# A change to a kernel

A Trainium2 kernel in raw Bass. Each change is traced through the code before it is run; then its result is given, and at the end why.

## The inputs

From the reference program:

~~~python
kernel_name = 'mk_xattn_ffn_d4_seqx_r8_81a8c9'
~~~

The reference program's inputs, by name, type and shape:

~~~text
x: float32 [8, 128, 512]
ctx_4096: float32 [8, 128, 512]
itok_BxS2_0_2047: int32 [8, 128]
mask_1x1xSxS2_ff0: float32 [1, 1, 128, 128]
L0_xattn_Wq: float32 [512, 512]
L0_xattn_Wk: float32 [512, 128]
L0_xattn_Wv: float32 [512, 128]
L0_xattn_Wo: float32 [512, 512]
L0_ffn_gate_t: int32 [1792, 512]
L0_ffn_up_t: int32 [1792, 512]
L0_ffn_down_t: int32 [512, 1792]
L0_ffn_gate_s: float32 [1792]
L0_ffn_up_s: float32 [1792]
L0_ffn_down_s: float32 [512]
L1_xattn_Wq: float32 [512, 4096]
L1_xattn_Wk: float32 [512, 1024]
L1_xattn_Wv: float32 [512, 1024]
L1_xattn_Wo: float32 [4096, 512]
L1_xattn_q_norm_w: float32 [128]
L1_xattn_k_norm_w: float32 [128]
L1_ffn_router_w: float32 [8, 512]
L1_ffn_router_b: float32 [8]
L1_ffn_A: float32 [8, 16, 512]
L1_ffn_Bm: float32 [8, 512, 16]
L2_xattn_Wq: float32 [512, 512]
L2_xattn_Wk: float32 [512, 128]
L2_xattn_Wv: float32 [512, 128]
L2_xattn_Wo: float32 [512, 512]
L2_ffn_W_gate: float32 [512, 8]
L2_ffn_b_gate: float32 [8]
L2_ffn_W_e: float32 [8, 512, 512]
L2_ffn_b_e: float32 [8, 512]
L3_xattn_q_proj_w: float32 [4096, 512]
L3_xattn_k_proj_w: float32 [1024, 512]
L3_xattn_v_proj_w: float32 [1024, 512]
L3_xattn_o_proj_w: float32 [512, 4096]
L3_xattn_q_norm_w: float32 [128]
L3_xattn_k_norm_w: float32 [128]
L3_ffn_base_w: float32 [512, 512]
L3_ffn_base_b: float32 [512]
L3_ffn_A: float32 [64, 512]
L3_ffn_B: float32 [16, 512, 64]
L3_ffn_router_w: float32 [16, 512]
~~~

## The kernel

This version passes the check below. Parts that the changes do not touch are left out, as marked.

~~~python
from contextlib import ExitStack
import numpy as np
import concourse.bass as bass
from concourse import mybir
F32 = mybir.dt.float32
F16 = mybir.dt.float16
BF16 = mybir.dt.bfloat16
I32 = mybir.dt.int32
U32 = mybir.dt.uint32
ALU = mybir.AluOpType
ACT = mybir.ActivationFunctionType
AXX = mybir.AxisListType.X
P = 128
B = 8
S = 128
# ... lines 16 to 19 left out
HPG = 4
ND = 16
# ... lines 22 to 29 left out
UNSCALE = 1.0 / WSCALE
QKV = DC * (HPG * P) + DC * 2 * P
WOUT = HPG * D
MAX_SCALE = 64.0
# ... lines 34 to 42 left out
for _name, _n in (("ident", P), ("max_head", HPG), ("iota", 16), ("gate_s", FC), ("up_s", FC),
# ... lines 44 to 48 left out
def weight_items():
    items, qkv, out = [], 0, 0
    def a(name, i, n, scaled=True):
        nonlocal qkv
        items.append((name, i, n, "qkv", qkv, scaled))
        qkv += 1
    def o(name, i, n, scaled=True):
        nonlocal out
        items.append((name, i, n, "out", out, scaled))
# ... lines 58 to 79 left out
        a("w_ffn2", e, 2048)
    a("w_qkv3", 0, QKV)
    for g in range(1, G):
        a("w_qkv3", g, QKV)
        o("w_out3", g, WOUT)
    a("w_ffn3a", 0, 2048 + 320)
    o("w_ffn3b", 0, 2048)
    a("w_ffn3b", 1, 2048)
    return items
ITEMS = weight_items()
NUMBER = {(name, i): k for k, (name, i, *_rest) in enumerate(ITEMS)}
PIECES = 4
# ... lines 92 to 98 stand in the diff
def piece_of(k, p):
    w = ITEMS[k][2] // PIECES
    return slice(p * w, (p + 1) * w)
CTX_AT = {0: (1,), 3: (2,), 4: (3,), 6: (4, 5), 7: (6, 7)}
# ... lines 103 to 109 stand in the diff
def ffn0_pieces(v):
    j, q = divmod(v, 4)
    if j + 1 < FP:
        k = NUMBER["w_ffn0", j + 1]
        if q < 2:
            return [(k, 2 * q), (k, 2 * q + 1)]
        return [(NUMBER["w_ffn0d", j], p) for p in range(PIECES)] if q == 2 else []
    if q == 0:
        return [(NUMBER["w_ffn0d", j], p) for p in range(PIECES)]
    return [(NUMBER["w_qkv1", 0], 2 * q - 2), (NUMBER["w_qkv1", 0], 2 * q - 1)] if q < 3 else []
def ffn2_tile(r):
    return (r // B, r % B) if r < 6 * B else (6 + r % 2, (r - 6 * B) // 2)
# ... lines 122 to 147 left out
TILES, LATE = (2, 1), (0, 1)
# ... lines 149 to 157 left out
NARROW_LOADS = [{b: NUMBER[item] + 2 for item, b in t.items()} for t in (
# ... lines 159 to 173 left out
def build(nc, ins, out):
    ctx = ExitStack()
    with ctx:
        def sb(name, shape, dt):
            return ctx.enter_context(nc.sbuf_tensor(name, [P] + shape, dt))
# ... lines 179 to 217 left out
        w_comb = sb("w_comb", [2], F32)
        masked = sb("masked", [HPG * S], F32)
        bd_hi, bd_lo = sb("bd_hi", [2, 4 * HPG * S], F16), sb("bd_lo", [2, 4 * HPG * S], F16)
        qh_hi, qh_lo = bd_hi, bd_lo
        ctx_raw = [expert_b[:, 2 * h:2 * h + 2, :] for h in range(4)]
        rope_ab = sb("rope_ab", [2, D], F32)
        rope_flat = rope_ab[:, :, :].rearrange("p a b -> p (a b)")
        rope_a, rope_b = rope_ab[:, 0, :], rope_ab[:, 1, :]
        ropek_a, ropek_b = sb("ropek_a", [P], F32), sb("ropek_b", [P], F32)
        posf = sb("posf", [B], F32)
        angle, turns, red = (sb(n, [B, 2, 8], F32) for n in ("angle", "turns", "red"))
# ... lines 229 to 235 stand in the diff
        max_parts = sb("max_parts", [4 * P], F16)
        max_slots = max_parts[:, :].rearrange("p (c s m j h t) -> p s j t m c h", s=4, m=2, j=2, h=HPG, t=2)[:, 3, 0]
        bd_flat = bd_lo[:, :, :].rearrange("p a b -> p (a b)")
        q_home = [bd_hi[:, 0, :], bd_hi[:, 1, :], bd_flat[:, 2048:4096]]
        k_home = [bd_flat[:, 0:1024], bd_flat[:, 1024:2048], kT[:, :, :].rearrange("p a b -> p (a b)")]
        def qst(b):
            return q_home[b % 3]
        def kst(b):
            return k_home[b % 3].rearrange("p (c m t) -> p c m t", c=4, m=2)
        def max_rows(b):
            return q_home[b % 3][96:128, :].rearrange("p (c h t) -> p h c t", c=4, h=HPG)
        q_parts = hid_flat[:, :].bitcast(F16)
        p16 = hid_flat[:, :].bitcast(F16)
        def p_part(part, h, tiles):
            at = part * tiles * HPG * S
            return p16[:, at:at + tiles * HPG * S].rearrange("p (j h t) -> p j h t", j=tiles, h=HPG)[:, :, h, :]
        def p_turned_slot(s, tiles):
            return 0 if tiles == 2 else s % 2 * 2 * HPG * S
        def p_turned_part(s, part, j, tiles):
            at = p_turned_slot(s, tiles) + (part * tiles + j) * HPG * S
            return pT_flat[:, at:at + HPG * S]
# ... lines 257 to 288 left out
        def q_bank(p):
            return bank[S0 if p in (1, 3) else Q]
# ... lines 291 to 298 left out
        bank = [ctx.enter_context(nc.psum_tensor(f"bank{i}", [P, 512], F32)) for i in range(8)]
        Q, KV, S0, S1, PT0, PT1, O, Y = range(8)
        def ln_bank(n, b):
            return bank[(O, Y, S1)[b % 3] if n == 0 else (Q, KV, S0)[b % 3] if n in (1, 5) and b < 6 else 4 + b % 4]
        def ln_slot(n, b):
            return (xn_slot if n in (1, 3, 4, 5, 7) or n == 0 and b < 2 else flow_slot)[b % 4]
        def gate_unit(v):
            j, ch, hf = v // 4, v // 2 % 2, v % 2
            return (j, hf, ch) if j in (0, FP - 1) else (j, ch, hf)
        def down_bank(r):
            return bank[DOWN_BANK[DOWN_LATE.index(r)] if r in DOWN_LATE else 4 + r % 4]
        def s_bank(b, g):
            return bank[(S0, KV, PT0, PT1)[g % 4] if b == 0 else (S0, KV if g < 4 else Q)[g % 2]]
        def o_bank(t):
            return bank[(S1, O, Y)[t % 3]]
        def halves16(q):
            return bank[q][:, :].bitcast(F16)
        def c(name):
            a, b = COLS[name]
            return const[:, a:b]
        ident = c("ident")
        def landed(k, p):
            src = raw[:, k % 2, 0:ITEMS[k][2]]
            if not ITEMS[k][5] and ITEMS[k][0] != "w_ffn0d":
                src = src.bitcast(I32)
            return src[:, piece_of(k, p)], WSCALE if ITEMS[k][5] else 1.0
# ... lines 325 to 350 left out
        (nb_projq, nb_proj, nb_maxT, nb_oT, nb_out) = (
            sem("nb_" + n) for n in ("projq", "proj", "maxT", "oT", "outp"))
# ... lines 353 to 356 left out
        (nb_vlo, nb_rope_q, nb_rope_k, nb_qlo, nb_klo, nb_max_hi, nb_max_lo, nb_max_rows, nb_inv, nb_on, nb_olo,
         nb_y, ng_max) = (
            sem(n) for n in ("nb_vlo", "nb_rope_q", "nb_rope_k", "nb_qlo", "nb_klo", "nb_max_hi", "nb_max_lo",
                             "nb_max_rows", "nb_inv", "nb_on", "nb_olo", "nb_y", "ng_max"))
        nb_max_rows_act, k_zero = sem("nb_max_rows_act"), sem("k_zero")
# ... lines 362 to 374 left out
        def _(sp):
# ... lines 376 to 400 left out
            def turn_probs(n, s):
# ... lines 402 to 405 left out
                at = p_turned_slot(s, TILES[n])
                sp.wait_ge(w_phi, U + 1)
                sp.dma_start_transpose(pT_flat[:, at:at + runs * S].rearrange("p (r t) -> p r t", r=runs),
                                       p16[:, 0:runs * S]).then_inc(w_turned_hi, 16)
                at += runs * S
                sp.wait_ge(w_plo, U + 1)
                sp.dma_start_transpose(pT_flat[:, at:at + runs * S].rearrange("p (r t) -> p r t", r=runs),
                                       p16[:, runs * S:2 * runs * S]).then_inc(w_turned, 16)
            def turn_narrow(n, b):
# ... lines 415 to 419 left out
                sp.wait_ge(nb_qparts if n == 0 else nb_qlo, b + 1)
# ... lines 421 to 468 left out
        def _(pool):
            def ones(n):
# ... lines 471 to 474 left out
                for m in range(2):
                    op = pool.memset(k_part_slots[:, 3, m], MAX_SCALE)
# ... lines 477 to 483 left out
            def ctx_low(b):
                pool.wait_ge(ctx_hi_split, b + 1)
                pool.tensor_tensor(ctxT_lo[:, :, b * S:(b + 1) * S], expert_b[:, b, :].rearrange("p (c t) -> p c t", c=DC),
                                   ctxT_hi[:, :, b * S:(b + 1) * S], ALU.subtract).then_inc(ctx_split, 1)
            def roped_q(b):
                pool.wait_ge(nb_rope_q, b + 1)
                if b:
                    pool.wait_ge(nb_qparts, b)
                pool.tensor_tensor(qn[:, :], rope_a, rope_b, ALU.add).then_inc(nb_qn, 1)
            def roped_k(b):
                pool.wait_ge(nb_rope_k, b + 1)
                if b:
                    pool.wait_ge(nb_kparts, b)
                pool.tensor_tensor(kn[:, 0:P], ropek_a[:, :], ropek_b[:, :], ALU.add).then_inc(nb_kn, 1)
            def q_lo(b):
                pool.wait_ge(nb_qhi, b + 1)
                pool.tensor_tensor(q_part_slots[:, 1], qn[:, :].rearrange("p (m c d) -> p m c d", m=2, d=ND),
                                   q_part_slots[:, 0], ALU.subtract).then_inc(nb_qparts, 1)
            def k_lo(b):
# ... lines 503 to 508 stand in the diff
                if j >= 4:
                    pool.wait_ge(ng_attn, J - 3)
                p32, hi, lo = p_ring(j)
                pool.tensor_tensor(lo, p32, hi, ALU.subtract).then_inc(ng_plo, 1)
            def narrow(n, rope):
                if rope:
                    roped_q(0)
                    roped_k(0)
                    q_lo(0)
                    k_lo(0)
                for j in range(-G, UNITS):
                    b, g = divmod(j, G)
                    f, p = b + 1, b + 2
                    if rope and b == -1 and g in CTX_AT:
                        for t in CTX_AT[g]:
                            ctx_low(t)
                    if j >= 0:
                        probs_lo(n, j)
                    if rope and g == 2 and p < B:
# ... lines 528 to 533 stand in the diff
                        k_lo(p)
            ones(0)
            zeros(0)
            pool.memset(max_parts[:, :], 0.0)
            pool.wait_ge(raw_loaded[0], 16)
            src, scale = landed(0, 1)
            hi, lo = split_to(0, 1)
            scaled = rope_flat[:, 0:QKV // PIECES]
            pool.tensor_scalar(scaled, src, scale, 1.0, ALU.mult, ALU.mult).then_inc(first_scaled, 1)
            pool.wait_ge(first_scaled, 1)
            pool.wait_ge(hi_split, 2)
            pool.tensor_tensor(lo, scaled, hi, ALU.subtract).then_inc(first_low, 1)
            ctx_low(0)
            pool.wait_ge(const_loaded, 16)
            pool.tensor_copy(ident_16[:, :], ident)
# ... lines 549 to 553 left out
            pool.tensor_tensor(wgate2_lo[:, :], wgate2[:, :], wgate2_hi[:, :], ALU.subtract).then_inc(wgate2_split, 1)
# ... lines 555 to 562 left out
        def _(pe):
# ... lines 564 to 601 left out
            def narrow(n, name, filler):
# ... lines 603 to 607 left out
                def proj_q(b, chunks):
                    if chunks[0] == 0:
                        pe.wait_ge(ln_lo, 2 * n * 2 * B + b + 1)
                        if b:
                            pe.wait_ge(nb_rope_q if n == 0 else nb_qlo, b)
                        if b >= 3:
                            pe.wait_ge(ng_max, (n * B + b - 1) * G)
                    mm = passes(bank[Q][:, :], [(xnT_hi[:, k, tok(b)], xnT_lo[:, k, tok(b)], wqh[:, k, :], wql[:, k, :])
# ... lines 616 to 618 left out
                def proj_kv(b, chunks=(0, 1, 2, 3)):
                    if n == 0 and chunks[0] == 0:
                        pe.wait_ge(ctx_split, b + 1)
                    if b and chunks[0] == 0:
                        pe.wait_ge(ng_max, (n * B + b - 1) * G + (6 if b == 1 else 4))
                        pe.wait_ge(nb_vlo, n * B + b)
                        if n == 1:
                            pe.wait_ge(nb_klo, b)
                    mm = passes(bank[KV][:, 0:256], [(ctxT_hi[:, k, tok(b)], ctxT_lo[:, k, tok(b)], wkh[:, k, :],
                                                      wkl[:, k, :]) for k in chunks], start=chunks[0] == 0,
                                stop=chunks[-1] == 3)
                    if chunks[-1] == 3:
                        mm.then_inc(nb_proj, 1)
                    if b == B - 1 and chunks[-1] == 3:
                        pe.wait_ge(nb_proj, (n + 1) * B)
                        pe.sem_inc(qkv_used, 1)
                def scores(b, e):
                    BB = n * B + b
                    J = BB * G + e
                    if e == 0:
# ... lines 639 to 641 left out
                        if b:
                            pe.wait_ge(nb_max_rows, BB)
                            pe.wait_ge(nb_max_rows_act, BB)
                    if n == 1 and b == 0 and e == 2:
                        pe.wait_ge(ln_lo, 4 * n * B + 6)
                    if b == 0 and e >= 4:
                        pe.wait_ge(ng_max, J - 3)
                    elif b:
                        pe.wait_ge(ng_max, J - 1)
                    if 1 <= b < B - 1 and e == 5:
                        pe.wait_ge(nb_rope_q if n == 0 else nb_qlo, b + 2)
                    ch, two = divmod(e, 2)
                    for i in range(2):
                        at = (ch * HPG + 2 * two + i) * P
                        mm = pe.matmul(s_bank(b, e)[:, i * 256:(i + 1) * 256], qst(b)[:, at:at + P],
                                       kst(b)[:, ch].rearrange("p m t -> p (m t)"), start=True, stop=True)
# ... lines 658 to 669 stand in the diff
                    if g == 0:
                        pe.wait_ge(nb_max_rows, n * B + b + 1)
                        pe.wait_ge(nb_max_rows_act, n * B + b + 1)
                    if j >= 2:
                        pe.wait_ge(ng_exp, n * UNITS + j - 1)
                    m, ch = divmod(g, 4)
                    pe.matmul(bank[PT0 + j % 2][:, :], kst(b)[:, ch, m, :], qst(b)[:, ch * 512:(ch + 1) * 512],
                              start=True, stop=True).then_inc(ng_turned, 1)
                def attend(j):
                    b, g = divmod(j, G)
                    BB = n * B + b
                    pe.wait_ge(ng_plo, n * UNITS + j + 1)
# ... lines 682 to 692 left out
                    for h in range(HPG):
                        at = (g % 4 * HPG + h) * (ND + 1)
                        mm = passes(o_bank(2 * b + g // 4)[:, at:at + ND + 1],
# ... lines 696 to 717 left out
                def early(b):
# ... lines 719 to 722 left out
                    if b == 5 and n == 1:
                        proj_kv(0)
                if n == 0:
# ... lines 726 to 730 left out
                    proj_kv(0)
                else:
                    normed(4, early)
                for j in range(-G, UNITS + 4):
# ... lines 735 to 739 left out
                        for e in scores_at(f, g)[:1]:
                            scores(f, e)
                    if 2 <= j <= UNITS + 1:
                        attend(j - 2)
                    if g in PROJ_Q_AT and p < B:
                        proj_q(p, PROJ_Q_AT[g])
                    if n == 0 and b == -1 and g in (1, 3, 4):
                        for t in {1: (2, 3), 3: (4, 5), 4: (6, 7)}[g]:
                            turn_tile(0, t)
                    if f < B:
                        for e in scores_at(f, g)[1:]:
# ... lines 751 to 758 stand in the diff
                        out_proj(b - 1, OUT_PROJ_AT[g])
                    if b == B - 1 and g >= 3:
                        turn_tile(4 * n + 1, g - 3)
                    if b == B and g < 3:
                        filler(g)
                    if g == 3 and b == B:
                        out_proj(b - 1, (0, 1, 2, 3))
            def gate_up(v, parts=(0, 1)):
                j, ch, hf = gate_unit(v)
                slot = ITEMS[NUMBER["w_ffn0", j]][4] % 2
                if v % 4 == 0 and parts[0] == 0:
# ... lines 770 to 772 left out
                for part in parts:
                    a = part * 1024 + ch * 512
# ... lines 775 to 789 left out
            def ffn0():
                def down_proj(j, b):
# ... lines 792 to 805 left out
                    mm = passes(down_bank(r)[:, :],
                                [(hid_hi[:, j % 2, ch, tok(b)], hid_lo[:, j % 2, ch, tok(b)],
                                  wo_hi[:, slot, ch * 512:(ch + 1) * 512],
                                  wo_lo[:, slot, ch * 512:(ch + 1) * 512]) for ch in range(2)])
# ... lines 810 to 847 left out
            def wide(n, ln, name, tiles):
                par_a, par_o = ITEMS[NUMBER["w_qkv" + name, 0]][4] % 2, ITEMS[NUMBER["w_out" + name, 0]][4] % 2
                width = tiles * S
                def scores(U, s):
# ... lines 852 to 855 left out
                    for h in range(HPG):
                        bk, at = divmod(h * width, 512)
                        q = slice(h * 512 + b * S, h * 512 + (b + 1) * S)
                        mm = passes(bank[S0 + bk][:, at:at + width],
# ... lines 860 to 1001 left out
            def turn_mixed(n, b, chunks):
# ... lines 1003 to 1005 left out
                for k in range(chunks):
                    at = bank[b % 2 if n == 0 else k // 4]
                    mm = pe.transpose(at[:, k % 4 * P:(k % 4 + 1) * P], mixed[:, b % 2, k * P:(k + 1) * P], ident)
# ... lines 1009 to 1136 left out
        def _(act):
            def high(k, p):
# ... lines 1139 to 1146 left out
                src, scale = landed(k, p)
                act.activation(split_to(k, p)[0], src, ACT.Copy, scale=scale).then_inc(hi_split, 1)
            def inverse_roots(n, g):
# ... lines 1150 to 1153 left out
                act.activation(ln_r0[:, lo:hi], ln_log[:, lo:hi], ACT.Exp, scale=-0.5).then_inc(ln_act, 1)
            def tile_high(n, b):
                act.wait_ge(ln_T, n * B + b + 1)
                act.activation(xnT_hi[:, :, b * S:(b + 1) * S],
                               ln_bank(n, b)[:, :].rearrange("p (c t) -> p c t", c=DC), ACT.Copy).then_inc(ln_hi, 1)
            def flow_norm(n, g):
                lo, hi = LN_GROUPS[n][g]
                act.wait_ge(ln_shift, flow_link(n, g) + 1)
                for b in range(lo, hi):
                    if b >= 4:
                        act.wait_ge(ln_T, n * B + b - 3)
                    act.activation(flow_slot[b % 4], x[:, b, :], ACT.Identity, bias=ln_b[:, b:b + 1],
                                   scale=ln_r[:, b:b + 1]).then_inc(ln_norm, 1)
# ... lines 1167 to 1172 left out
            def ctx_high(b):
                act.wait_ge(ctx_loaded[b // 2], 16)
                act.activation(ctxT_hi[:, :, b * S:(b + 1) * S], expert_b[:, b, :].rearrange("p (c t) -> p c t", c=DC),
                               ACT.Copy).then_inc(ctx_hi_split, 1)
            def narrow(n, rope):
                def q_part(b):
# ... lines 1179 to 1181 left out
                    if rope:
                        act.wait_ge(nb_qn, b + 1)
                        src, scale = qn[:, :], 1.0
                    else:
                        act.wait_ge(nb_projq, BB + 1)
                        src, scale = bank[Q][:, :], 0.25 * UNSCALE
                    for slot in (0, 2):
                        op = act.activation(q_part_slots[:, slot], src.rearrange("p (m c d) -> p m c d", m=2, d=ND), ACT.Copy,
                                            scale=scale)
                    op.then_inc(nb_qhi, 1)
                def k_part(b):
                    BB = n * B + b
                    if b:
                        act.wait_ge(nb_kturned, 16 * BB)
                    else:
                        act.wait_ge(nb_kzero, n + 1)
                    if rope:
                        act.wait_ge(nb_kn, b + 1)
                        src, scale = kn[:, 0:P], 1.0
                    else:
                        src, scale = bank[KV][:, 0:P], UNSCALE
                    for slot in (0, 1):
                        op = act.activation(k_part_slots[:, slot], src.rearrange("p (m c d) -> p m c d", m=2, d=ND), ACT.Copy,
                                            scale=scale)
                    op.then_inc(nb_khi, 1)
                def v_part(b):
                    BB = n * B + b
                    act.wait_ge(nb_proj, BB + 1)
                    if rope:
                        act.wait_ge(nb_rope_k, b + 1)
                    if b >= 4:
                        act.wait_ge(ng_attn, (BB - 3) * G)
                    act.activation(vn_hi[:, b % 4, :, 0:ND], bank[KV][:, P:2 * P].rearrange("p (g d) -> p g d", d=ND), ACT.Copy,
# ... lines 1215 to 1224 stand in the diff
                    if J == 0:
                        act.wait_ge(ln_T, B)
                    if j >= 4:
                        act.wait_ge(ng_plo, J - 3)
                        act.wait_ge(ng_attn, J - 3)
                    p32, hi, lo = p_ring(j)
                    act.activation(p32, bank[PT0 + j % 2][:, :], ACT.Exp)
                    act.activation(hi, bank[PT0 + j % 2][:, :], ACT.Exp).then_inc(ng_exp, 1)
                def out_hi(b):
                    act.wait_ge(nb_oT, n * B + b + 1)
                    if b:
                        act.wait_ge(nb_out, n * B + b)
                    act.activation(oT_hi[:, :], o_bank(2 * b + 1)[:, :], ACT.Copy).then_inc(nb_ohi, 1)
                q_part(0)
                v_part(0)
                k_part(0)
# ... lines 1241 to 1243 left out
                for j in range(-G, UNITS + 4):
                    b, g = divmod(j, G)
                    f, p = b + 1, b + 2
                    if n == 0 and b == -1:
# ... lines 1248 to 1255 left out
                        if g == 2:
                            flow_norm(0, 3)
                        if g == 3:
                            tile_high(0, 4)
                            tile_high(0, 5)
                            ctx_high(2)
                            ctx_high(3)
                        if g == 5:
                            tile_high(0, 6)
                            tile_high(0, 7)
                            for t in range(4, B):
# ... lines 1267 to 1279 stand in the diff
                        q_part(p)
                    ln = 4 * n + 1
                    if b == B - 1:
                        if g == 1:
                            inverse_roots(ln, 0)
                        if g >= 3:
                            tile_high(ln, g - 3)
                        if g == 4:
                            inverse_roots(ln, 1)
                    if b == B and g == 0:
                        tile_high(ln, 5)
                    if b == B and g == 1:
                        inverse_roots(ln, 2)
                    for k, pc in narrow_pieces(n, j):
                        high(k, pc)
# ... lines 1295 to 1300 left out
            def gate(v):
                j, ch, hf = gate_unit(v)
# ... lines 1303 to 1305 left out
                cc = 2 * j + ch
                act.activation(silu[:, v % 2, :], bank[2 * (v % 2)][:, :], ACT.Silu,
                               scale=c("gate_s")[:, cc:cc + 1]).then_inc(f0_silu, 1)
# ... lines 1309 to 1318 left out
            def wide(n, tiles):
                width = tiles * S
                nr = 4 + tiles
                def queries(p):
# ... lines 1323 to 1325 left out
                    act.activation(squares[:, 0:512], q_bank(p)[:, :], ACT.Square, scale=UNSCALE)
                    act.activation(sq_hi, q_bank(p)[:, :], ACT.Square, scale=UNSCALE).then_inc(w_sqq, 1)
                    act.activation(qh_hi[:, p // 4 % 2, p % 4 * 512:(p % 4 + 1) * 512], q_bank(p)[:, :], ACT.Copy,
                                   scale=w_comb[:, n:n + 1]).then_inc(w_qhi, 1)
                def root(chain, lo, hi):
                    act.activation(rms_log[:, lo:hi], rms_a[:, lo:hi], ACT.Ln).then_inc(w_log, 1)
                    act.wait_ge(w_log, n * CHAINS + chain)
                    act.activation(rms_r0[:, lo:hi], rms_log[:, lo:hi], ACT.Exp, scale=-0.5).then_inc(w_rms0, 1)
# ... lines 1334 to 1336 left out
                def keys_hi(u, chain):
# ... lines 1338 to 1341 left out
                    for j in range(tiles):
                        op = act.activation(k16[:, u % 2, j * P:(j + 1) * P], kv_bank(u)[:, 2 * j * P:(2 * j + 1) * P], ACT.Copy,
                                            scale=rms_r[:, (u - 2) % 8, 4 + j:5 + j])
                    op.then_inc(w_khi, 1)
                def keys_of(u):
# ... lines 1347 to 1350 left out
                    act.activation(v_hi[:, u % 4, 0:width].rearrange("p (j s) -> p j s", j=tiles), kv[:, :, P:2 * P],
                                   ACT.Copy, scale=UNSCALE).then_inc(w_vhi, 1)
# ... lines 1353 to 1384 left out
                def step(s):
# ... lines 1386 to 1389 left out
                    def soft():
                        if s < UNITS:
# ... lines 1392 to 1394 left out
                            for h in range(HPG):
                                bk, at = divmod(h * width, 512)
                                if tiles == 2:
                                    src, scale = bank[S0 + bk][:, at:at + width], rms_r[:, ring + h, s % 4:s % 4 + 1]
                                else:
                                    src, scale = masked[:, h * S:(h + 1) * S], 1.0
                                op = act.activation(probs[:, par, h * width:(h + 1) * width], src, ACT.Exp,
                                                    bias=negmax[:, par, h:h + 1], scale=scale, accum_out=total[:, par, h:h + 1])
# ... lines 1403 to 1410 left out
                    def roots():
                        if has_k or has_q:
# ... lines 1413 to 1419 left out
                            act.activation(rms_r0[:, lo:hi], rms_log[:, lo:hi], ACT.Exp, scale=-0.5).then_inc(w_rms0, 1)
                    def out_hi():
                        if 1 <= s - LATE[n] <= UNITS:
# ... lines 1423 to 1425 left out
                            act.activation(oT_hi[:, :], bank[O][:, :], ACT.Copy).then_inc(w_ohi, 1)
                    def probs_hi():
                        if s < UNITS:
# ... lines 1429 to 1431 left out
                            for h in range(HPG):
                                pr = probs[:, par, h * width:(h + 1) * width].rearrange("p (j t) -> p j t", j=tiles)
                                op = act.activation(p_part(0, h, tiles), pr, ACT.Copy, scale=inv_total[:, par, h:h + 1])
# ... lines 1435 to 1462 left out
            def router(n, E, low, soft):
                if n == 2:
                    for q in range(2):
                        act.wait_ge(rt_done, B + q + 2)
                        act.activation(down[:, 4 * q:4 * q + 4, 0:low], quad(q)[:, :, E:E + low], ACT.Copy,
                                       scale=0.5 * UNSCALE).then_inc(rt_copy, 1)
                elif low:
                    for b in range(B):
                        act.wait_ge(rt_done, n * B + b + 1)
                        act.activation(down[:, b, 0:low], bank[b][:, E:E + low], ACT.Copy, scale=0.5 * UNSCALE).then_inc(rt_copy, 1)
# ... lines 1473 to 1475 left out
            def mix(n, chunks):
                for b in range(B):
# ... lines 1478 to 1480 left out
                    for k in range(0, chunks, 4):
                        w = min(4, chunks - k) * P
                        src = bank[b % 2 if n == 0 else k // 4]
                        op = act.activation(mixT(n, b)[0][:, k * P:k * P + w], src[:, 0:w], ACT.Copy)
                    op.then_inc(mx_hi, 1)
            def ffn2():
                def relu(r):
# ... lines 1488 to 1493 left out
                    act.activation(hid[:, r % 2, :], ytmp[:, r % 2, :], ACT.Relu, scale=route[:, b, e:e + 1]).then_inc(e_relu, 1)
# ... lines 1495 to 1532 left out
        def _(dve):
            def low(k, p):
                dve.wait_ge(hi_split, PIECES * k + p + 1)
                src, scale = landed(k, p)
                hi, lo = split_to(k, p)
                op = dve.scalar_tensor_tensor(lo, src, scale, hi, ALU.mult, ALU.subtract)
                if p == PIECES - 1:
                    op.then_inc(split_done, 1)
            def scale_down(j):
                k = NUMBER["w_ffn0d", j]
                dve.wait_ge(raw_loaded[k % 2], 16 * (k // 2 + 1))
                src = raw[:, k % 2, 0:1024].rearrange("p (c n) -> p c n", c=2)
                dve.scalar_tensor_tensor(src, src.bitcast(I32), WSCALE, c("down_s").unsqueeze(1).broadcast_to([P, 2, D]),
                                         ALU.mult, ALU.mult).then_inc(down_scaled, 1)
            def newton(x_, r0, t, r, done, at):
                dve.tensor_tensor(t, r0, r0, ALU.mult).then_inc(done, 1)
                dve.wait_ge(done, at + 1)
                dve.scalar_tensor_tensor(t, t, -0.5, x_, ALU.mult, ALU.mult).then_inc(done, 1)
                dve.wait_ge(done, at + 2)
# ... lines 1552 to 1574 left out
            def norm_tile(n, b):
# ... lines 1576 to 1581 left out
                dve.tensor_scalar(slot, x[:, b, :], mv[:, b, 0:1], ln_r[:, b:b + 1], ALU.subtract,
# ... lines 1583 to 1587 left out
            def low_part(n, b):
                dve.wait_ge(ln_hi, n * B + b + 1)
                dve.tensor_tensor(xnT_lo[:, :, b * S:(b + 1) * S], ln_bank(n, b)[:, :].rearrange("p (c t) -> p c t", c=DC),
                                  xnT_hi[:, :, b * S:(b + 1) * S], ALU.subtract).then_inc(ln_lo, 1)
# ... lines 1592 to 1638 left out
            def narrow(n, rope):
                def heads(ap, h):
                    return ap.rearrange("p (h d) -> p h d", h=h)
                def q_part(b):
                    BB = n * B + b
                    if rope:
# ... lines 1645 to 1648 left out
                        products(heads(bank[Q][:, :], 32), heads(rope_a, 32), heads(rope_b, 32), cs, sn, 32, nb_rope_q)
                    else:
                        dve.wait_ge(nb_qhi, BB + 1)
                        for m in range(2):
                            op = dve.scalar_tensor_tensor(q_part_slots[:, 1, m], heads(bank[Q][:, m * 256:(m + 1) * 256], 16),
                                                          0.25 * UNSCALE, q_part_slots[:, 0, m], ALU.mult, ALU.subtract)
                        op.then_inc(nb_qlo, 1)
# ... lines 1656 to 1667 left out
                def kv_low(b):
                    BB = n * B + b
                    dve.wait_ge(nb_vhi, BB + 1)
                    if not rope:
                        dve.wait_ge(nb_khi, BB + 1)
                    dve.scalar_tensor_tensor(vn_lo[:, b % 4, :, 0:ND], heads(bank[KV][:, P:2 * P], G), UNSCALE,
                                             vn_hi[:, b % 4, :, 0:ND], ALU.mult, ALU.subtract).then_inc(nb_vlo, 1)
                    if not rope:
                        for m in range(2):
                            op = dve.scalar_tensor_tensor(k_part_slots[:, 2, m], heads(bank[KV][:, m * 64:(m + 1) * 64], 4), UNSCALE,
                                                          k_part_slots[:, 0, m], ALU.mult, ALU.subtract)
                        op.then_inc(nb_klo, 1)
# ... lines 1680 to 1709 stand in the diff
                    BB = n * B + b
                    t = 2 * BB + half
                    dve.wait_ge(ng_attn, BB * G + 4 * half + 4)
                    o = o_bank(2 * b + half)[:, 0:16 * (ND + 1)].rearrange("p (h d) -> p h d", h=16)
                    dve.reciprocal(inv_total_n[:, half, :], o[:, :, ND]).then_inc(nb_inv, 1)
                    dve.wait_ge(nb_inv, t + 1)
                    if BB:
                        dve.wait_ge(nb_oT, BB)
                    dve.tensor_tensor(heads(on[:, half * 256:(half + 1) * 256], 16), o[:, :, 0:ND],
                                      inv_total_n[:, half, :].unsqueeze(2).broadcast_to([P, 16, ND]), ALU.mult).then_inc(nb_on, 1)
                def out_lo(b):
                    dve.wait_ge(nb_ohi, n * B + b + 1)
                    dve.tensor_tensor(oT_lo[:, :], o_bank(2 * b + 1)[:, :], oT_hi[:, :], ALU.subtract).then_inc(nb_olo, 1)
# ... lines 1723 to 1729 left out
                if rope:
# ... lines 1731 to 1738 left out
                kv_low(0)
                for j in range(-G, UNITS + 5):
# ... lines 1741 to 1743 left out
                        tile_stats(6, x_loaded[3], 16)
                        tile_stats(7, x_loaded[3], 16)
                        variances(0, 3)
                        flow_roots(0, 2)
                    if g == 0 and b >= 2:
                        add(b - 2)
                    if g == 1 and b >= 1:
                        normalise(b - 1, 1)
                    if not rope and g == 3 and p < B:
                        q_part(p)
                    if f < B:
# ... lines 1755 to 1761 stand in the diff
                        if g in (2, 3, 4):
                            low_part(0, 2 * g - 2)
                            low_part(0, 2 * g - 1)
                    if rope and g == 1 and p < B:
                        q_part(p)
                    if g == (4 if b < B else 3) and b >= 1:
                        out_lo(b - 1)
                    if rope and g == 6 and p < B:
# ... lines 1770 to 1778 stand in the diff
                        if g == 0:
                            variances(ln, 0)
                        if g == 1:
                            roots(ln, 0)
                            norm_tile(ln, 0)
                            variances(ln, 1)
                        if 2 <= g <= 4:
                            norm_tile(ln, g - 1)
                        if g == 5:
                            roots(ln, 1)
                        if g in (5, 6):
                            norm_tile(ln, g - 1)
                        if g >= 3:
                            low_part(ln, g - 3)
                    if b == B and g == 0:
                        low_part(ln, 5)
                    if b == B and g == 1:
                        variances(ln, 2)
                        roots(ln, 2)
                        norm_tile(ln, 6)
                    if b == B and g == 3:
                        low_part(ln, 6)
                        if n == 0:
# ... lines 1802 to 1808 stand in the diff
                norm_tile(ln, 7)
                low_part(ln, 7)
            def hidden(v):
                j, ch, hf = gate_unit(v)
                cc = 2 * j + ch
                dve.wait_ge(f0_silu, v + 1)
                if v == 0:
                    dve.wait_ge(ln_T, B + 7)
                if v >= 2:
                    dve.wait_ge(f0_split, v - 1)
                dve.scalar_tensor_tensor(hid[:, v % 2, :], bank[2 * (v % 2) + 1][:, :], c("up_s")[:, cc:cc + 1],
# ... lines 1820 to 1824 left out
                dve.tensor_copy(hid_hi[:, j % 2, ch, where], hid[:, v % 2, :]).then_inc(f0_split_hi, 1)
                dve.wait_ge(f0_split_hi, v + 1)
                dve.tensor_tensor(hid_lo[:, j % 2, ch, where], hid[:, v % 2, :], hid_hi[:, j % 2, ch, where],
                                  ALU.subtract).then_inc(f0_split, 1)
# ... lines 1829 to 1872 left out
            def wide(n, tiles, eps):
# ... lines 1874 to 1880 left out
                def values_low(s):
                    kv = kv_bank(s)[:, 0:tiles * 256].rearrange("p (j s) -> p j s", j=tiles)
                    v = (s + 2) % 4
                    dve.scalar_tensor_tensor(v_lo[:, v, 0:width].rearrange("p (j s) -> p j s", j=tiles),
                                             kv[:, :, P:2 * P], UNSCALE,
                                             v_hi[:, v, 0:width].rearrange("p (j s) -> p j s", j=tiles),
                                             ALU.mult, ALU.subtract).then_inc(w_vlo, 1)
                def queries(p):
                    dve.wait_ge(w_sqq, n * UNITS + p + 1)
                    dve.tensor_tensor(sq_lo, squares[:, 0:512], sq_hi, ALU.subtract).then_inc(w_sqlo, 1)
                    dve.wait_ge(w_qhi, n * UNITS + p + 1)
                    piece = slice(p % 4 * 512, (p % 4 + 1) * 512)
                    dve.scalar_tensor_tensor(qh_lo[:, p // 4 % 2, piece], q_bank(p)[:, :], w_comb[:, n:n + 1],
                                             qh_hi[:, p // 4 % 2, piece], ALU.mult, ALU.subtract).then_inc(w_qlo, 1)
                def keys_low(s):
                    dve.wait_ge(w_khi, n * UNITS + s + 3)
                    for j in range(tiles):
                        op = dve.scalar_tensor_tensor(k16[:, s % 2, (tiles + j) * P:(tiles + j + 1) * P],
                                                      kv_bank(s)[:, 2 * j * P:(2 * j + 1) * P], rms_r[:, s % 8, 4 + j:5 + j],
                                                      k16[:, s % 2, j * P:(j + 1) * P], ALU.mult, ALU.subtract)
# ... lines 1901 to 1937 left out
                def step(s):
# ... lines 1939 to 1942 left out
                    def maxima():
                        if s < UNITS:
# ... lines 1945 to 1948 left out
                            if tiles == 2:
                                for k in range(2):
                                    op = dve.tensor_reduce(rawmax[:, 2 * k:2 * k + 2],
                                                           bank[S0 + k][:, :].rearrange("p (h t) -> p h t", h=2), AXX, ALU.max,
# ... lines 1953 to 1956 left out
                            else:
                                for h in range(HPG):
                                    op = dve.scalar_tensor_tensor(masked[:, h * S:(h + 1) * S], bank[S0][:, h * S:(h + 1) * S],
# ... lines 1960 to 1978 left out
                    def out_lo():
                        if 1 <= s - LATE[n] <= UNITS:
                            dve.wait_ge(w_ohi, U - LATE[n])
                            dve.tensor_tensor(oT_lo[:, :], bank[O][:, :], oT_hi[:, :], ALU.subtract).then_inc(w_olo, 1)
                    def probs_lo():
                        if s < UNITS:
# ... lines 1985 to 1987 left out
                            for h in range(HPG):
                                pr = probs[:, par, h * width:(h + 1) * width].rearrange("p (j t) -> p j t", j=tiles)
                                op = dve.scalar_tensor_tensor(p_part(1, h, tiles), pr, inv_total[:, par, h:h + 1],
                                                              p_part(0, h, tiles), ALU.mult, ALU.subtract)
# ... lines 1992 to 2047 left out
            def router(n, E, bias, low, soft, eps):
# ... lines 2049 to 2068 left out
                if soft:
                    route_link(dve.tensor_reduce(rmax[:, :], lg, AXX, ALU.max))
                    route_link(dve.tensor_tensor(rprob[:, :, 0:E], lg, rmax[:, :].unsqueeze(2).broadcast_to([P, B, E]),
                                                 ALU.subtract))
# ... lines 2073 to 2104 left out
            def mix(n, E, R, scale):
# ... lines 2106 to 2118 left out
                def mixed_low(b):
                    dve.wait_ge(mx_hi, n * B + b + 1)
                    hi, lo = mixT(n, b)
                    for k in range(0, chunks, 4):
                        w = min(4, chunks - k) * P
                        src = bank[b % 2 if n == 0 else k // 4]
                        op = dve.tensor_tensor(lo[:, k * P:k * P + w], src[:, 0:w], hi[:, k * P:k * P + w], ALU.subtract)
                    op.then_inc(mx_lo, 1)
                def add(b):
# ... lines 2128 to 2131 left out
                    dve.scalar_tensor_tensor(x[:, b, :], y, scale, x[:, b, :], ALU.mult, ALU.add).then_inc(mx_add, 1)
# ... lines 2133 to 2223 left out
def lay_out(a):
# ... lines 2225 to 2245 left out
    d["w_ffn0"] = np.stack([np.concatenate([_chunks(w[:, (2 * j + ch) * P:(2 * j + ch + 1) * P]) for w in (gt, ut)
                                            for ch in range(2)], 1) for j in range(FP)])
# ... lines 2248 to 2258 left out
    cols = {
        "ident": np.eye(P), "max_head": (row >= 96) & (row % 16 < 8) & (row // 2 % HPG == np.arange(HPG)), "iota": np.broadcast_to(np.arange(16), (P, 16)),
# ... lines 2261 to 2266 left out
    return {k: np.ascontiguousarray(v) for k, v in d.items()}
def make(nc, arrays):
    ins = {}
    for name, v in arrays.items():
# ... lines 2271 to 2273 left out
def kernel(**inputs):
# ... lines 2275 to 2277 left out
    arrays = lay_out({k: np.asarray(v) for k, v in inputs.items()})
    make(nc, arrays)
    r = run_bass_kernel_spmd(nc, [{f"in_{k}_dram": v for k, v in arrays.items()}], core_ids=[0])
    return np.ascontiguousarray(r.results[0]["out_0_dram"].transpose(1, 0, 2))
~~~

## The check

Each version is built for the chip and then run in the instruction-level simulator with its race detector on. The run must end, and the outputs must be finite and agree with the reference within bounds. A version can fail by a data race, a semaphore race, a deadlock, NaN or inf, wrong values, a read of memory that it has not written, or a refusal by the build. The simulator fills memory that was never written with NaN and refuses most reads of bytes that still belong to an earlier tile.

## Change 1, to the kernel above

~~~diff
--- before.py
+++ after.py
@@ -92,7 +92,8 @@
 SCORES_AT = {2: (0, 1), 3: (2, 3), 4: (4, 5), 5: (6,), 6: (7,)}
 FIRST_SCORES_AT = {2: (0, 1), 3: (2, 3), 4: (4, 5), 5: (6, 7)}
 PROJ_Q_AT = {0: (0,), 1: (1, 2, 3)}
-PROJ_KV_AT = {5: (0,), 6: (1, 2, 3)}
+PROJ_KV_AT = {4: (0,), 5: (1,), 6: (2, 3)}
+FIRST_KV_AT = {5: (0,), 6: (1, 2, 3)}
 OUT_PROJ_AT = {6: (0,), 7: (1, 2, 3)}
 def scores_at(f, g):
     return (SCORES_AT if f else FIRST_SCORES_AT).get(g, ())
@@ -103,7 +104,7 @@
 def narrow_pieces(n, j):
     items = ((NUMBER["w_out0", 0], NUMBER["w_ffn0", 0]) if n == 0 else
              (NUMBER["w_out2", 0], NUMBER["w_ffn2", 0]))
-    for k, at in zip(items, ((-3, -2, -1, 0), (23, 24, 31, 32)) if n == 0 else ((-3, -2, 0, 1), (22, 25, 26, 29))):
+    for k, at in zip(items, ((-3, -2, 5, 6), (21, 22, 29, 30))):
         if j in at:
             return [(k, at.index(j))]
     return []
@@ -229,7 +230,7 @@
         trig = sb("trig", [B, 2, 8], F32)
         cosw, sinw = sb("cosw", [B, ND], F32), sb("sinw", [B, ND], F32)
         inv_total_n = sb("inv_total_n", [2, 16], F32)
-        negmax_n = sb("negmax_n", [32], F32)
+        negmax_n, max_scaled = sb("negmax_n", [32], F32), sb("max_scaled", [32], F32)
         hid = sb("hid", [2, D], F32)
         hid_flat = hid[:, :, :].rearrange("p a b -> p (a b)")
         ident_16 = sb("ident_16", [P], F16)
@@ -503,6 +504,11 @@
                 pool.wait_ge(nb_khi, b + 1)
                 pool.tensor_tensor(k_part_slots[:, 2], kn[:, 0:P].rearrange("p (m c d) -> p m c d", m=2, d=ND),
                                    k_part_slots[:, 0], ALU.subtract).then_inc(nb_kparts, 1)
+            def max_lo(n, b):
+                BB = n * B + b
+                pool.wait_ge(nb_max_hi, BB + 1)
+                src = max_scaled[:, :].rearrange("p (m c h) -> p m c h", m=2, c=4)
+                pool.tensor_tensor(max_slots[:, 1], src, max_slots[:, 0], ALU.subtract).then_inc(nb_max_lo, 1)
             def probs_lo(n, j):
                 J = n * UNITS + j
                 pool.wait_ge(ng_exp, J + 1)
@@ -528,6 +534,8 @@
                         roped_q(p)
                     if rope and g == 4 and p < B:
                         q_lo(p)
+                    if g == 5 and f < B:
+                        max_lo(n, f)
                     if rope and g == 5 and p < B:
                         roped_k(p)
                     if rope and g == 7 and p < B:
@@ -658,12 +666,9 @@
                     mm.then_inc(ng_scores, 1)
                 def turn_max(b):
                     pe.wait_ge(nb_max_lo, n * B + b + 1)
-                    if b == 0:
-                        pe.wait_ge(nb_rope_q if n == 0 else nb_qlo, 2)
-                    for to in (S0, Q):
-                        for ch in range(4):
-                            mm = pe.transpose(halves16(to)[:, ch * P:(ch + 1) * P], max_parts[:, ch * P:(ch + 1) * P],
-                                              ident_16[:, :])
+                    for ch in range(4):
+                        mm = pe.transpose(halves16(S0)[:, ch * P:(ch + 1) * P], max_parts[:, ch * P:(ch + 1) * P],
+                                          ident_16[:, :])
                     mm.then_inc(nb_maxT, 1)
                 def turned_scores(j):
                     b, g = divmod(j, G)
@@ -751,8 +756,9 @@
                             scores(f, e)
                     if g == (2 if b < B else 2) and b >= 1:
                         out_T(b - 1)
-                    if g in PROJ_KV_AT and p < B:
-                        proj_kv(p, PROJ_KV_AT[g])
+                    kv_at = PROJ_KV_AT if p > 1 else FIRST_KV_AT
+                    if g in kv_at and p < B:
+                        proj_kv(p, kv_at[g])
                     if g == 7 and f < B:
                         turn_max(f)
                     if g in OUT_PROJ_AT and 1 <= b < B:
@@ -1215,10 +1221,9 @@
                                    scale=UNSCALE).then_inc(nb_vhi, 1)
                 def spread_max(b):
                     act.wait_ge(nb_maxT, n * B + b + 1)
-                    src = halves16(Q)[96:128, 0:512].rearrange("p (c t) -> p c t", c=4)
-                    for h in (2, 3):
-                        op = act.activation(max_rows(b)[:, h], src, ACT.Copy, scale=c("max_head")[96:128, h:h + 1])
-                    op.then_inc(nb_max_rows_act, 1)
+                    src = halves16(S0)[96:128, 0:512].rearrange("p (c t) -> p c t", c=4)
+                    act.activation(max_rows(b)[:, 3], src, ACT.Copy,
+                                   scale=c("max_head")[96:128, 3:4]).then_inc(nb_max_rows_act, 1)
                 def soft(j):
                     J = n * UNITS + j
                     act.wait_ge(ng_turned, J + 1)
@@ -1267,13 +1272,16 @@
                                 ctx_high(t)
                     if not rope and g == 2 and p < B:
                         q_part(p)
+                    if g == 7 and p < B:
+                        v_part(p)
+                        if not rope:
+                            k_part(p)
                     if 0 <= j < UNITS:
                         soft(j)
+                    if rope and g == 7 and p < B:
+                        k_part(p)
                     if g == 7 and f < B:
                         spread_max(f)
-                    if g == 7 and p < B:
-                        v_part(p)
-                        k_part(p)
                     if g == (4 if b < B else 3) and b >= 1:
                         out_hi(b - 1)
                     if rope and g == 4 and p < B:
@@ -1680,30 +1688,25 @@
                 def row_max(b, g):
                     BB = n * B + b
                     dve.wait_ge(ng_scores, BB * G + g + 1)
-                    if g == 0 and BB:
-                        dve.wait_ge(nb_max_lo, BB)
                     ch, two = divmod(g, 2)
                     at = ch * HPG + 2 * two
                     dve.tensor_reduce(negmax_n[:, :].rearrange("p (m h) -> p h m", m=2)[:, at:at + 2, :],
                                       s_bank(b, g)[:, :].rearrange("p (i m t) -> p i m t", i=2, m=2), AXX, ALU.max,
                                       negate=True).then_inc(ng_max, 1)
-                def max_halves(b):
+                def max_hi(b):
                     BB = n * B + b
                     dve.wait_ge(ng_max, (BB + 1) * G)
                     if BB:
                         dve.wait_ge(nb_maxT, BB)
+                        dve.wait_ge(nb_max_lo, BB)
                     src = negmax_n[:, :].rearrange("p (m c h) -> p m c h", m=2, c=4)
-                    dve.tensor_scalar(max_slots[:, 0], src, 1 / MAX_SCALE, None, ALU.mult).then_inc(nb_max_hi, 1)
-                    dve.wait_ge(nb_max_hi, BB + 1)
-                    for m in range(2):
-                        op = dve.scalar_tensor_tensor(max_slots[:, 1, m], src[:, m], 1 / MAX_SCALE, max_slots[:, 0, m],
-                                                      ALU.mult, ALU.subtract)
-                    op.then_inc(nb_max_lo, 1)
+                    dve.tensor_scalar(max_slots[:, 0], src, 1 / MAX_SCALE, None, ALU.mult)
+                    dve.tensor_scalar(max_scaled[:, :], negmax_n[:, :], 1 / MAX_SCALE, None, ALU.mult).then_inc(nb_max_hi, 1)
                 def spread_max(b):
                     BB = n * B + b
                     dve.wait_ge(nb_maxT, BB + 1)
                     src = halves16(S0)[96:128, 0:512].rearrange("p (c t) -> p c t", c=4)
-                    for h in (0, 1):
+                    for h in (0, 1, 2):
                         op = dve.tensor_scalar(max_rows(b)[:, h], src, c("max_head")[96:128, h:h + 1], None, ALU.mult)
                     op.then_inc(nb_max_rows, 1)
                 def normalise(b, half):
@@ -1755,7 +1758,7 @@
                         for e in scores_at(f, g):
                             row_max(f, e)
                             if e == G - 1:
-                                max_halves(f)
+                                max_hi(f)
                     if n == 0 and b == -1:
                         if g == 1:
                             flow_roots(0, 3)
@@ -1770,9 +1773,11 @@
                         k_rope(p)
                     if g == 7 and 0 <= b < B:
                         normalise(b, 0)
+                    if not rope and g == 6 and p < B:
+                        kv_low(p)
                     if g == 6 and f < B:
                         spread_max(f)
-                    if g == 6 and p < B:
+                    if rope and g == 6 and p < B:
                         kv_low(p)
                     ln = 4 * n + 1
                     if b == B - 1:
@@ -1802,7 +1807,7 @@
                             hidden(0)
                     if g == 4 and b == B:
                         add(b - 1)
-                    for k, pc in narrow_pieces(n, j - 1):
+                    for k, pc in narrow_pieces(n, j - 2):
                         low(k, pc)
                 variances(ln, 3)
                 roots(ln, 3)
~~~

### Trace

1. The hunks, in diff order.
- The `PROJ_KV_AT` schedule moves to g = 4, 5, 6, with `FIRST_KV_AT` for p = 1. This concerns bank KV.
- `narrow_pieces` uses one timetable for both layers: (-3,-2,5,6) and (21,22,29,30).
- `max_scaled` is new: [P, 32] fp32, 128 bytes per partition.
- Pool gains `max_lo(n, b)`, called at g == 5.
- PE `turn_max` writes S0 only, and a wait on `nb_rope_q`/`nb_qlo` goes.
- The PE loop picks `kv_at`.
- ACT `spread_max` now reads S0 instead of Q and writes head 3 only.
- In the ACT loop, `v_part` (and `k_part` without rope) moves before `soft`; `spread_max` comes last.
- DVE `row_max` loses its `nb_max_lo` wait. `max_halves` becomes `max_hi`, and `spread_max` takes heads 0, 1, 2.
- DVE calls are renamed and `kv_low` moves earlier without rope. `low` runs two steps behind.

2. KV projection. For p = 2, b = 0: f = 1, and scores(1,1) and scores(1,3) use KV at g = 2 and 3. At g = 4, `proj_kv(2, (0,))` waits for `ng_max` >= (nB+1)*8 + 4, which is row_max(1,3). It also waits for `nb_vlo` >= nB+2, which is kv_low(1). Later odd scores use Q (`KV if g < 4 else Q`). For p = 7 the same holds: `ng_max` >= (nB+6)*8+4. For p = 1, KV holds scores(0,5), and the bound of 6 with the old places g = 5, 6 covers row_max(0,5). The chunks (0), (1), (2,3) keep `start` at chunk 0 and `stop` at 3. KV is safe here.

3. `max_scaled` and `max_slots`. Who writes before the Pool reads? DVE issues a tensor_scalar into `max_slots[:, 0]`, then one into `max_scaled` with `nb_max_hi`. Pool waits for `nb_max_hi` >= BB+1. The increment on the last of two operations is the form `q_part` uses with `op.then_inc(nb_qhi, 1)`. VectorE is strict FIFO in the Trainium skill's PSUM page, and its next operation is held until the pipe empties, so the second completion covers the first. For BB = 1, DVE waits for `nb_maxT` >= 1 (transposes done) and `nb_max_lo` >= 1 (Pool's reads done) before rewriting. Pool's write of slot 1 follows `nb_max_hi`, hence `nb_maxT` too. Each of these overwrites has its line.

4. The removed wait in `row_max`. Can row_max(b+1,0) overwrite `negmax_n` while `max_hi(b)` reads it? DVE runs `spread_max(b)` between them and waits for `nb_maxT` >= BB+1. PE signals that after `nb_max_lo` >= BB+1, which Pool signals after `nb_max_hi` >= BB+1. The chain reaches the finished reads, so this closes.

5. Operand legality. Pool reads `max_scaled` and `max_slots`, all SBUF. The pattern p m c h has three free dims, like Pool's `q_lo`. Column order (m, c, h) equals the order `row_max` stores. The values are the same negmax/64, with hi in fp16 and the residue in lo.

6. `turn_max`. S0 last held scores(f,6), or scores(0,4) when f = 0. `nb_max_lo` implies `ng_max` >= (BB+1)*8, so those reads ended. The dropped wait guarded Q, which is no longer written here. scores(f+1,0) waits for both `nb_max_rows` and `nb_max_rows_act`, so S0 is not rewritten early either.

7. Readers of S0 after the transpose. DVE `spread_max(b)`: `dve.wait_ge(nb_maxT, BB + 1)`, then three reads of `halves16(S0)[96:128, 0:512]`. ACT `spread_max(b)`: `act.wait_ge(nb_maxT, n * B + b + 1)`, then one read of the same slice. Formerly ACT read Q and DVE read S0, and PE made both copies. Does anything order the two now? ACT before its read: `v_part(p)` waits for `nb_proj` and, with rope, `nb_rope_k`, which DVE raises before its `spread_max`. `soft` waits on PE and Pool, and `k_part` on `nb_kn`, `nb_kturned` or `nb_kzero`. None is raised after DVE's spread reads. DVE before its read: without rope, `kv_low` waits for `nb_vhi` and `nb_khi`, both raised before ACT's spread. `nb_max_rows` and `nb_max_rows_act` are waited on only by PE in the printed lines.

8. Are two reads harmless? The Trainium skill's PSUM page says that two engines on one bank and 32-partition quadrant at once raise a collision, reads against reads included, ScalarE with VectorE named. Here the bank is S0, the quadrant 96 to 127, and the bytes are identical. The surrounding code keeps such reads apart: `v_part` with rope waits for `nb_rope_k` before touching KV although it reads other columns than the K rope, and without rope `kv_low` waits for both `nb_vhi` and `nb_khi` before its first KV read. The new pair has no such wait. It recurs for b = 0 to 7 in both narrow layers. The rows written are disjoint (heads 0 to 2 against 3), so only the bank is in dispute.

9. Does the moved work close a cycle? Pool at g = 5 waits for `nb_max_hi(f)`, which DVE gives at g = 6 after scores(f,7). PE at that point needs `ng_plo` for attend(j-2), two units back, which Pool has already done. DVE's `k_rope(p)` follows `max_hi(f)`, and Pool's `roped_k(p)` follows `max_lo`. ACT's `v_part(p)` before `soft` at g = 7 needs only PE's and DVE's g = 6 work. With rope, `k_part` comes after `soft`, so Pool's probs_lo(g = 7) is not starved. Without rope, `kv_low` before `spread_max` needs ACT parts issued before `soft`. These orders have no loop.

10. Weight pieces. The last `w_out` piece is low at DVE j = 6 + 2 = 8; `out_proj(0)` starts at b = 1, g = 6, j = 14. The second item ends at j = 32, inside the loop. The load table and SP's split waits are left out, so whether a load there blocks a turn cannot be settled.

11. Weighing. Space grows by 128 bytes, and the arithmetic stands. The fault found is the ACT and DVE read of S0 rows 96:128, released by one semaphore and unordered on any schedule, first met at n = 0, b = 0. The hidden load order is a lesser doubt, as is whether the detector counts read against read. The expected failure is a PSUM bank conflict.

Verdict before the run: it fails with a data race (chance of passing: 24 in 100).

### Result

The version failed with a data race.

~~~text
PsumBankConflict: PSUM bank conflict (core 0): Activation READ(bank2) and the earlier DVE READ(bank2) both use PSUM bank 2, partitions 96-127, and nothing orders them: the earlier instruction is DVE instruction #104 and engine Activation is only synchronized with DVE instructions through #101.
Prior Instruction I-25195 : DVE TensorScalarPtr out=[dt.float16@bd_hi_set+393472:[[4096, 32], [512, 4], [1, 128]]] in=[dt.float16@bank2_set+98304:[[1024, 32], [1, 512]], dt.float32@const_set+129538:[[1348, 32], [1, 1]]] op0=AluOpType.mult reverse0=False op1=AluOpType.bypass reverse1=False apply_transpose=False is_tensor_scalar_addr=False is_scalar_tensor_tensor=False is_tensor_tensor_scan=False negate_second_output=False  update:S[nb_max_rows]++1
Current Instruction I-18755 : ACT Activation wait:S[nb_maxT]>=1 out=[dt.float16@bd_hi_set+393600:[[4096, 32], [512, 4], [1, 128]]] in=[dt.float16@bank2_set+98304:[[1024, 32], [1, 512]], 0, dt.float32@const_set+129539:[[1348, 32], [1, 1]], 0] func=ActivationFunctionType.Copy  update:S[nb_max_rows_act]++1
~~~

## Trying a fix

Steps 7 and 8 found it: the message's bank 2 is S0, partitions 96-127. DVE #104 is the read that raises `nb_max_rows`; Activation waits only for `nb_maxT` >= 1 and is ordered after DVE through #101.

~~~diff
--- before.py
+++ after.py
@@ -1222,4 +1222,5 @@
                 def spread_max(b):
                     act.wait_ge(nb_maxT, n * B + b + 1)
+                    act.wait_ge(nb_max_rows, n * B + b + 1)
                     src = halves16(S0)[96:128, 0:512].rearrange("p (c t) -> p c t", c=4)
                     act.activation(max_rows(b)[:, 3], src, ACT.Copy,
~~~

`nb_max_rows` rises on DVE's last spread read, once per tile, so ACT now reads S0 after all three. DVE's work before it needs only ACT parts issued earlier, `v_part` and `k_part` included, so no cycle appears. The next increment follows PE's wait for `nb_max_rows_act`, hence ACT's wait. The remaining risk is a second fault in the left-out loads or in the moved KV and weight work. Chance of passing: 77 in 100.

The patched version passed the check.

The run confirms that ordering ACT's read behind DVE's ends the conflict and starts no deadlock; the patched version was not run on a chip. This cures the fault with one wait and keeps every line of the change. It gives up the overlap of the two spread reads, which one bank and quadrant does not allow. The moved projections, `max_lo` and weight pieces passed only together, so no hunk is proven alone.

## Why change 1 failed

The Trainium skill's PSUM page decides the case: two engines on one PSUM bank and quadrant must be ordered, reads against reads included.

Before the change, `for to in (S0, Q):` and ACT's read of `halves16(Q)` kept the two spread reads in different banks.

A chip would be harmed too if the reads overlap: the page reports ScalarE-read with VectorE-read raising `PSUM_COLLISION` and mostly returning wrong data.

The trace in hindsight. The forecast before the first run was right, and steps 7 and 8 decided it.

Step 3 is false in "its next operation is held until the pipe empties": the Trainium skill's VectorE page holds an operation only when a start quadrant changes or after certain pointer scalars. Both `tensor_scalar` calls in `max_hi` start in quadrant 0 with no pointer scalar, so the second is not held.

Step 9 is false for f = 0 in "DVE gives at g = 6 after scores(f,7)": `FIRST_SCORES_AT` has `5: (6, 7)`, so it is g = 5.

The first result settles that the checker counts read against read. Step 10's load order rested on left-out lines; the patched version keeps that timetable and passed.

To carry over. When a change puts accesses of two engines on one PSUM bank and quadrant, look for a wait, or a chain of waits through other engines, that orders one access after the other. Two reads need it as much as a read and a write.
